# A change to a kernel

A Trainium2 kernel in raw Bass. Each change is traced through the code before it is run; then its result is given, and at the end why.

## The inputs

From the reference program:

~~~python
kernel_name = 'mk_decoder_postln_d1_seqx_r4_ef8fb2'
~~~

The reference program's inputs, by name, type and shape:

~~~text
x: float32 [16, 256, 256]
ctx_1024: float32 [16, 77, 256]
L0_attn_in_w: float32 [512, 256]
L0_attn_in_b: float32 [512]
L0_attn_conv_w: float32 [512, 1, 4]
L0_attn_conv_b: float32 [512]
L0_attn_xp_w: float32 [32, 512]
L0_attn_xp_b: float32 [32]
L0_attn_out_w: float32 [256, 16]
L0_attn_out_b: float32 [256]
L0_xattn_gamma_media: float32 [256]
L0_xattn_beta_media: float32 [256]
L0_xattn_gamma_lat: float32 [256]
L0_xattn_beta_lat: float32 [256]
L0_xattn_Wq: float32 [256, 1024]
L0_xattn_bq: float32 [1024]
L0_xattn_Wkv: float32 [256, 2048]
L0_xattn_bkv: float32 [2048]
L0_xattn_Wo: float32 [1024, 256]
L0_xattn_bo: float32 [256]
L0_ffn_expert_embeddings: float32 [8, 256]
L0_ffn_first_linear: float32 [8, 512, 256]
L0_ffn_second_linear: float32 [8, 256, 512]
~~~

## The kernel

This version passes the check below. Parts that the changes do not touch are left out, as marked.

~~~python
from contextlib import ExitStack
import numpy as np
import concourse.bass as bass
from concourse import mybir
F32 = mybir.dt.float32
F32R = mybir.dt.float32r
U32 = mybir.dt.uint32
ALU = mybir.AluOpType
ACT = mybir.ActivationFunctionType
AX = mybir.AxisListType
P = 128
B, S, D = 16, 256, 256
CTX = 77
H, DH = 8, 128
INNER = H * DH
DI, NST, TAPS = 512, 16, 4
E, I = 8, 512
NTOK = B * S
CAP = NTOK // E
EPS = 1e-5
KD = D // P
NT = S // P
NC = DI // P
KEYS = S + CTX
KCOL = KEYS + KEYS % 2
KT = 3
KROWS = [P, P, CTX]
ROW = D + 4
ST = CAP // P
QSCALE = float(DH) ** -0.5
S0, T0, AVB, WOB, G0 = 0, 2, 4, 5, 6
V_INB, V_CW, V_CB, V_BQ, V_BK, V_BV = 0, 4, 20, 24, 32, 40
V_GM, V_BM, V_GL, V_BL, V_N = 48, 50, 52, 54, 56
UNITS = [
    [("k", 1, "att"), ("v", 1, "att"), ("v", 2, "att")],
    [("k", 2, "att"), ("q", 1, "att"), ("in", 0, "nxt")],
    [("k", 3, "att"), ("in", 1, "nxt"), ("v", 3, "att")],
    [("k", 4, "att"), ("q", 2, "att"), ("v", 4, "att"), ("ctxT", 0, "nxt")],
    [("k", 5, "att"), ("xp", 0, "nxt"), ("v", 5, "att"), ("x2T", 0, "prv")],
    [("k", 6, "att"), ("q", 3, "att"), ("op", 0, "nxt"), ("dots", 0, "prv")],
    [("k", 7, "att"), ("ln", 0, "nxt"), ("ln", 1, "nxt")],
    [("cum", 0, "prv"), ("k", 0, "nxt"), ("q", 0, "nxt"), ("v", 0, "nxt")],
]
FLAT = [u for slot in UNITS for u in slot]
assert len(FLAT) % 2 == 0
def need(eng, sem, value):
    if isinstance(value, int) and value <= 0:
        return
    eng.wait_ge(sem, value)
def at(b, value):
    return isinstance(b, int) and b == value
def build(nc, x, xT, ctxt, in_w, xp_w, out_w, vecs, vec16, Wq, Wkv, Wo, bo, emb, W1, W2, out):
    slots = nc.dram_tensor("slots", (E * CAP + 4 * P, ROW), F32).ap()
    accd = nc.dram_tensor("accd", (NTOK + CAP, D), F32).ap()
    top = ExitStack()
    with top:
        def sb(name, shape, dt=F32, where=top):
            return where.enter_context(nc.sbuf_tensor(name, shape, dt))
        def sem(name):
            return top.enter_context(nc.semaphore(name))
        ps = top.enter_context(nc.psum_tensor("ps", [P, 8, 512], F32))
        ident = sb("ident", [P, P])
        powm = sb("powm", [P, 4])
        one = ExitStack()
        def s1(name, shape, dt=F32):
            return sb(name, shape, dt, one)
# ... lines 67 to 73 left out
        vec = s1("vec", [P, V_N])
# ... lines 75 to 84 left out
        kv_hi = [s1(f"kv_hi{i}", [P, KD, KCOL], F32R) for i in range(2)]
# ... lines 86 to 95 left out
        oT_hi = s1("oT_hi", [P, 2, S], F32R)
        oT_lo = s1("oT_lo", [P, 2, S], F32R)
# ... lines 98 to 103 left out
        hp = s1("hp", [P, NC, S + TAPS - 1])
        cv = s1("cv", [P, NC, S])
        th = s1("th", [P, NC, S])
# ... lines 107 to 114 left out
        lnp = s1("lnp", [P, NT, D])
        x1 = [s1(f"x1_{i}", [P, NT, D]) for i in range(2)]
# ... lines 117 to 126 left out
        full = s1("full", [P, KD, KCOL])
        xb = s1("xb", [P, NT, D])
        c_st = s1("c_st", [P, NT, 6])
        c_mv = s1("c_mv", [P, NT, 2])
        c_vv = s1("c_vv", [P, NT])
        c_rs = s1("c_rs", [P, NT])
        xrow = s1("xrow", [P, NT, ROW])
        x2T = s1("x2T", [P, KD, S])
# ... lines 135 to 153 left out
        def s2(name, shape, dt=F32):
            return sb(name, shape, dt, two)
# ... lines 156 to 172 left out
        LR = 4
        LC = NTOK // (P * LR)
# ... lines 175 to 187 left out
        bvb_set, cvec_mm, cvec_set = sem("bvb_set"), sem("cvec_mm"), sem("cvec_set")
# ... lines 189 to 191 left out
        t_mm, pTh_set, pTl_set, av_mm, oTh_set, oTl_set, wo_mm = (
            sem("t_mm"), sem("pTh_set"), sem("pTl_set"), sem("av_mm"), sem("oTh_set"), sem("oTl_set"), sem("wo_mm"))
        k_mm, kh_set, kl_set = sem("k_mm"), sem("kh_set"), sem("kl_set")
        q_mm, qh_set, ql_set = sem("q_mm"), sem("qh_set"), sem("ql_set")
        v_mm, vh_set, vl_set = sem("v_mm"), sem("vh_set"), sem("vl_set")
        in_mm, hp_set, tap_set, cv_set, th_set, h2_set = (
            sem("in_mm"), sem("hp_set"), sem("tap_set"), sem("cv_set"), sem("th_set"), sem("h2_set"))
        xp_mm, e1_set, ut_set, th2_set, dec_set, gt_set, inp_set, ys_set = (
            sem("xp_mm"), sem("e1_set"), sem("ut_set"), sem("th2_set"), sem("dec_set"), sem("gt_set"),
            sem("inp_set"), sem("ys_set"))
        op_mm, xa_set, ast_set, amv_set, avv_set, ars_set = (
            sem("op_mm"), sem("xa_set"), sem("ast_set"), sem("amv_set"), sem("avv_set"), sem("ars_set"))
        lnp_set, x1p_set, x1_set, ln_mm, lnf_set = (
            sem("lnp_set"), sem("x1p_set"), sem("x1_set"), sem("ln_mm"), sem("lnf_set"))
        xst_set, xmv_set, xvv_set, xrs_set, cxn_set, ctx_mm, cxf_set = (
            sem("xst_set"), sem("xmv_set"), sem("xvv_set"), sem("xrs_set"), sem("cxn_set"), sem("ctx_mm"), sem("cxf_set"))
        kvh_set, kvl_set = sem("kvh_set"), sem("kvl_set")
        xb_set, cst_set, cmv_set, cvv_set, crs_set, x2_set, x2_st = (
            sem("xb_set"), sem("cst_set"), sem("cmv_set"), sem("cvv_set"), sem("crs_set"), sem("x2_set"), sem("x2_st"))
        x2T_mm, x2T_set, dots_mm, m8_set, i8_set, idx_set, mask_set, dd_set, w2u_set, den_set, w1_set = (
            sem("x2T_mm"), sem("x2T_set"), sem("dots_mm"), sem("m8_set"), sem("i8_set"), sem("idx_set"),
            sem("mask_set"), sem("dd_set"), sem("w2u_set"), sem("den_set"), sem("w1_set"))
        route_step, tot_set, cum_mm, seen_set, prod_set, rank_set, slot_set, sc_done = (
            sem("route_step"), sem("tot_set"), sem("cum_mm"), sem("seen_set"), sem("prod_set"), sem("rank_set"),
            sem("slot_set"), sem("sc_done"))
# ... lines 217 to 225 left out
        def need_apart(eng, sem, value):
            need(eng, sem, value)
            if not isinstance(value, int):
                eng.sem_inc(passed, 1)
        def freed(name, idx, b):
            return {
                "k": (kl_set, 8 * b + idx + 1), "q": (ql_set, 4 * b + idx + 1), "v": (vl_set, 6 * b + idx + 1),
                "in": (hp_set, 2 * b + idx + 1), "ctxT": (cxf_set, b + 1), "xp": (inp_set, b + 1),
                "op": (xa_set, b + 1), "ln": (lnf_set, 2 * b + idx + 1), "x2T": (x2T_set, b + 1),
                "dots": (i8_set, 2 * b + 2), "cum": (prod_set, b + 1),
            }[name]
        def batch_of(who, b):
            return {"att": b, "nxt": b + 1, "prv": b - 1}[who]
        def units(slot, have):
            at = sum(len(u) for u in UNITS[:slot])
            return [(*u, at + n) for n, u in enumerate(UNITS[slot]) if u[2] in have]
        def before(place, b, have, had):
            for n in range(place - 2, -1, -2):
                if FLAT[n][2] in have:
                    return freed(FLAT[n][0], FLAT[n][1], batch_of(FLAT[n][2], b))
            for n in range(len(FLAT) - 2 + place % 2, -1, -2):
                if FLAT[n][2] in had:
                    return freed(FLAT[n][0], FLAT[n][1], batch_of(FLAT[n][2], b - 1))
            return None
        def bank(place):
            return ps[:, G0 + place % 2, :]
        def bodies(eng, body):
            nxt, prv, att = {"nxt"}, {"prv"}, {"att"}
            body(-1, 1, nxt, set())
            body(0, 0, att | nxt, nxt)
            with eng.Fori(0, (B - 2) // 2) as i:
                for u in range(2):
                    body(2 * i + 1 + u, (1 + u) % 2, att | nxt | prv, att | nxt if u == 0 else att | nxt | prv)
            body(B - 1, (B - 1) % 2, att | prv, att | nxt | prv)
            body(B, B % 2, prv, att | prv)
        def ap(t):
            return t.bitcast(F32)
# ... lines 263 to 268 left out
        CHUNKS = [(wo_v[:, 4 * c:4 * c + 4, :], 3, c) for c in range(2)]
# ... lines 270 to 272 left out
        def wpart(w, which, k, lo_col, n):
            return w[:, which, 1024 * k + lo_col:1024 * k + lo_col + n]
# ... lines 275 to 298 left out
            def body(b, par, have, had):
                if "nxt" in have and not at(b, -1):
                    a = b + 1
                    need(sp, in_mm, 2 * a)
                    sp.dma_start(xts[:], xT_d[bass.ds(a, 1)].rearrange("o p k s -> (o p) k s")).then_inc(xT_ld, 16)
                    need(sp, cxn_set, a)
                    sp.dma_start(cxs[:], ctxt[bass.ds(a, 1)].rearrange("o p d -> (o p) d")).then_inc(ctx_ld, 16)
                    need(sp, xa_set, a)
                    sp.dma_start(xs[:], x_d[bass.ds(a, 1)].rearrange("o p t d -> (o p) t d")).then_inc(x_ld, 16)
                if "prv" in have:
                    c = b - 1
                    need(sp, x2_set, 2 * c + 2)
                    sp.dma_start(acc_rows[bass.ds(c, 1)].rearrange("o p t d -> (o p) t d"),
                                 xrow[:, :, 0:D]).then_inc(x2_st, 16)
# ... lines 313 to 343 left out
        def _(pe):
            def three(dst, hi1, lo1, hi2, lo2, first, last):
                pe.matmul(dst, hi1, lo2, start=first, stop=False, skip_group_check=True)
                pe.matmul(dst, lo1, hi2, start=False, stop=False, skip_group_check=True)
                return pe.matmul(dst, hi1, hi2, start=False, stop=last, skip_group_check=True)
            def scores(b, h):
                n = 8 * b + h
                need(pe, kl_set, n + 1)
                if h % 2 == 0:
                    need(pe, ql_set, 4 * b + h // 2 + 1)
                need(pe, exp_set, 2 * n)
                for t in range(NT):
                    c = (h % 2) * S + t * P
                    last = three(ps[:, S0 + t, 0:KCOL], q_hi[:, h // 2 % 2, c:c + P], q_lo[:, h // 2 % 2, c:c + P],
                                 k_hi[:, h % 2, :], k_lo[:, h % 2, :], True, True)
                last.then_inc(s_mm, 1)
            def turn(m, ring):
                need(pe, norm_set, 2 * m + 2)
                for j in range(KT):
                    if j == 0:
                        need(pe, pTl_set, 2 * m - 1)
                    if j == 2:
                        need(pe, pTl_set, 2 * m)
                    for t in range(NT):
                        r = KROWS[j]
                        last = pe.transpose(ps[0:r, T0 + j // 2, (j % 2) * S + t * P:(j % 2) * S + t * P + P],
                                            prob[:, ring, t, j * P:j * P + r], ident[:])
                    if j:
                        last.then_inc(t_mm, 1)
            def weighted(m, h, vdone):
                need(pe, pTl_set, 2 * m + 2)
                need(pe, vl_set, vdone)
                need(pe, oTl_set, m)
                for j in range(KT):
                    r, c = KROWS[j], slice(h * DH, (h + 1) * DH)
                    last = three(ps[:, AVB, 0:S], v_hi[0:r, j, c], v_lo[0:r, j, c], pT_hi[0:r, j, :], pT_lo[0:r, j, :],
                                 j == 0, j == KT - 1)
                last.then_inc(av_mm, 1)
            def project(m, h):
                need(pe, oTl_set, m + 1)
                for t in range(NT):
                    c = slice(t * P, (t + 1) * P)
                    last = three(ps[:, WOB, t * D:(t + 1) * D], oT_hi[:, h % 2, c], oT_lo[:, h % 2, c],
                                 w_hi[:, 3, h * D:(h + 1) * D], w_lo[:, 3, h * D:(h + 1) * D],
                                 h == 0 and t == 0, h == H - 1)
                last.then_inc(wo_mm, 1)
            def unit(name, idx, bb, par, g):
# ... lines 391 to 421 left out
                if name == "xp":
                    need(pe, h2_set, 2 * bb + 2)
                    for ct in range(NC):
                        last = pe.matmul(g[0:80, 0:S], xpw[:, ct, :], th[:, ct, :], start=ct == 0, stop=ct == NC - 1)
                    last.then_inc(xp_mm, 1)
                if name == "op":
                    need(pe, ys_set, bb + 1)
# ... lines 429 to 435 left out
                    last.then_inc(ctx_mm, 1)
                if name == "ln":
                    need(pe, lnp_set, 2 * bb + 2)
                    for t in range(NT):
                        last = pe.transpose(g[:, t * P:(t + 1) * P], lnp[:, t, idx * P:(idx + 1) * P], ident[:])
                    last.then_inc(ln_mm, 1)
                if name == "x2T":
                    need(pe, x2_set, 2 * bb + 2)
# ... lines 444 to 470 left out
            def body(b, par, have, had):
                for h in range(H):
                    m = 8 * b + h - 1
                    here = "att" in have
                    prev = here if h else "prv" in have
                    prev2 = here if h > 1 else "prv" in have
                    if here:
                        scores(b, h)
                    if prev:
                        turn(m, (h - 1) % 2)
                    for name, idx, who, place in units(h, have):
                        if free := before(place, b, have, had):
                            need(pe, *free)
                        if at(b, -1) and name == "k":
                            pe.wait_ge(w_lo_set, len(CHUNKS))
                        unit(name, idx, batch_of(who, b), par if who == "att" else 1 - par, bank(place))
                    if at(b, -1) and h == 1:
                        pe.wait_ge(w_lo_set, 2)
                        pe.wait_ge(bvb_set, 1)
                        bvb = cv[:].rearrange("p c s -> p (c s)")
                        for g in range(H):
                            for part in (w_lo, w_hi):
                                pe.matmul(ps[:, AVB, 0:D], bvb[:, g * P:(g + 1) * P],
                                          ap(part[:, 3, g * D:(g + 1) * D]), start=g == 0 and part is w_lo, stop=False)
                        pe.matmul(ps[:, AVB, 0:D], ones[0:1, :], bor[:], start=False, stop=True).then_inc(cvec_mm, 1)
                    if prev:
                        hh = (h - 1) % H
                        bb = b if h else b - 1
                        if at(b, 0) and h == 1:
                            pe.wait_ge(cvec_set, 1)
                        weighted(m, hh, 6 * bb + (3 if hh < 4 else 6))
                    if prev2:
                        if h == 2:
                            need(pe, xb_set, b)
                        project(m - 1, (h - 2) % H)
            bodies(pe, body)
            def rows(e, u, loaded):
                need(pe, xsl_ld[u], loaded)
                need(pe, xtl_set, 2 * e)
                for k in range(KD):
                    for s in range(ST):
                        last = pe.transpose(ps[:, k, s * P:(s + 1) * P], xsl[u][:, s, k * P:(k + 1) * P], ident[:])
                    last.then_inc(xt_mm, 1)
            def inner(e, u):
                need(pe, xtl_set, 2 * e + 2)
                need(pe, wl_set, 2 * e + 2)
                for i in range(I // P):
                    need(pe, hl_set, 4 * e - 3 + i)
                    for k in range(KD):
                        c = slice(k * I + i * P, k * I + (i + 1) * P)
                        last = three(ps[:, 2 + i, :], w1_hi[u][:, c], w1_lo[u][:, c], xs_hi[:, k, :], xs_lo[:, k, :],
                                     k == 0, k == KD - 1)
                    last.then_inc(h_mm, 1)
            def outer(e, u):
                need(pe, hl_set, 4 * e + 4)
                for s in range(ST):
                    if s % 2 == 0:
                        need(pe, yo_set, 4 * e - 2 + s)
                    for i in range(I // P):
                        c = slice(i * D, (i + 1) * D)
                        last = three(ps[:, 6 + s // 2, (s % 2) * D:(s % 2 + 1) * D], h_hi[:, i, s * P:(s + 1) * P],
                                     h_lo[:, i, s * P:(s + 1) * P], w2_hi[u][:, c], w2_lo[u][:, c],
                                     i == 0, i == I // P - 1)
                    if s % 2:
                        last.then_inc(o_mm, 1)
# ... lines 536 to 549 left out
        def _(act):
            IDN = ACT.Identity
            def unit(name, idx, bb, par, g):
                if name == "k":
                    n = 8 * bb + idx
                    need(act, k_mm, n + 1)
                    need(act, s_mm, n - 1)
                    act.activation(k_hi[:, idx % 2, :], g[:, 0:KCOL], IDN,
                                   bias=vec[:, V_BK + idx:V_BK + idx + 1]).then_inc(kh_set, 1)
                if name == "q":
                    n = 4 * bb + idx
                    need(act, q_mm, n + 1)
                    need(act, s_mm, 2 * n - 2)
                    for c in range(2):
                        h = 2 * idx + c
                        last = act.activation(q_hi[:, idx % 2, c * S:(c + 1) * S], g[:, c * S:(c + 1) * S], IDN,
                                              bias=vec[:, V_BQ + h:V_BQ + h + 1])
                    last.then_inc(qh_set, 1)
                if name == "v":
                    j, half = idx % KT, idx // KT
                    need(act, v_mm, 6 * bb + idx + 1)
                    need(act, av_mm, 8 * bb - 4 + 4 * half)
                    act.activation(v_hi[0:KROWS[j], j, half * 512:(half + 1) * 512], g[0:KROWS[j], :],
                                   ACT.Copy).then_inc(vh_set, 1)
                if name == "in":
                    need(act, in_mm, 2 * bb + idx + 1)
                    need(act, cv_set, 2 * bb - 1 + idx)
                    for c in range(2):
                        ct = 2 * idx + c
                        last = act.activation(hp[:, ct, TAPS - 1:], g[:, c * S:(c + 1) * S], IDN,
                                              bias=vec[:, V_INB + ct:V_INB + ct + 1])
                    last.then_inc(hp_set, 1)
                if name == "xp":
                    need(act, xp_mm, bb + 1)
                    act.activation(e1[:], g[0:NST, 0:S], ACT.Exp, bias=v16[:, 0:1], scale=0.5).then_inc(e1_set, 1)
                    need(act, ut_set, bb + 1)
                    act.activation(th2[:], ut[:], ACT.Tanh, scale=0.5).then_inc(th2_set, 1)
                    need(act, e1_set, bb + 1)
                    need(act, ys_set, bb)
                    act.activation(dec[:], e1[:], ACT.Exp, scale=-1.0).then_inc(dec_set, 1)
                if name == "ctxT":
                    need(act, ctx_mm, bb + 1)
                    need(act, kvl_set, 3 * bb - 2)
                    for k in range(KD):
                        last = act.activation(full[:, k, S:KEYS], g[:, k * 80:k * 80 + CTX], IDN,
                                              bias=vec[:, V_BM + k:V_BM + k + 1], scale=vec[:, V_GM + k:V_GM + k + 1])
                    last.then_inc(cxf_set, 1)
                if name == "ln":
                    need(act, ln_mm, 2 * bb + idx + 1)
                    need(act, kvl_set, 3 * bb - 1 + idx)
                    act.activation(full[:, idx, 0:S], g[:, 0:S], IDN, bias=vec[:, V_BL + idx:V_BL + idx + 1],
                                   scale=vec[:, V_GL + idx:V_GL + idx + 1]).then_inc(lnf_set, 1)
                if name == "x2T":
                    need(act, x2T_mm, bb + 1)
                    need(act, dots_mm, bb)
                    act.activation(x2T[:].rearrange("p k s -> p (k s)"), g, ACT.Copy).then_inc(x2T_set, 1)
                if name == "dots":
                    need(act, dd_set, bb + 1)
                    need(act, slot_set, bb)
                    act.activation(w2u[:], dd[:], ACT.Exp).then_inc(w2u_set, 1)
# ... lines 610 to 612 left out
            def body(b, par, have, had):
                for h in range(H):
                    n = 8 * b + h
                    here = "att" in have
                    prev = here if h else "prv" in have
                    if prev:
                        need(act, av_mm, n - 1)
                        need(act, t_mm, 2 * n - 1)
                        act.activation(pT_hi[:, 0:2, :].rearrange("p j s -> p (j s)"), ps[:, T0, :],
                                       ACT.Copy).then_inc(pTh_set, 1)
                        need(act, t_mm, 2 * n)
                        act.activation(pT_hi[0:CTX, 2, :], ps[0:CTX, T0 + 1, 0:S], ACT.Copy).then_inc(pTh_set, 1)
                    if here:
                        need(act, nmx_set, n + 1)
                        need(act, t_mm, 2 * n - 2)
                        for t in range(NT):
                            act.activation(prob[:, h % 2, t, 0:KEYS], ps[:, S0 + t, 0:KEYS], ACT.Exp,
                                           bias=nmx[:, h % 2, t:t + 1], scale=QSCALE,
                                           accum_out=rsum[:, h % 2, t:t + 1]).then_inc(exp_set, 1)
                    if at(b, -1):
                        _, which, half = CHUNKS[h]
                        need(act, raw_ld[h % 2], 16 * (h // 2 + 1))
                        act.activation(w_hi[:, which, 1024 * half:1024 * (half + 1)], raw[:, h % 2, :],
                                       ACT.Copy).then_inc(w_hi_set, 1)
                    for name, idx, who, place in units(h, have):
                        unit(name, idx, batch_of(who, b), par if who == "att" else 1 - par, bank(place))
                    if prev:
                        need(act, av_mm, n)
                        need(act, wo_mm, n - 2)
                        act.activation(oT_hi[:, (h - 1) % 2, :], ps[:, AVB, 0:S], ACT.Copy).then_inc(oTh_set, 1)
                    if h in (2, 3) and "nxt" in have:
                        a, u = b + 1, h - 2
                        need(act, cv_set, 2 * a + u + 1)
                        need(act, xp_mm, a)
                        act.activation(th[:, 2 * u:2 * u + 2, :], cv[:, 2 * u:2 * u + 2, :], ACT.Tanh,
                                       scale=0.5).then_inc(th_set, 1)
            bodies(act, body)
            def parts(e, u):
                need(act, w1r_ld, 16 * e + 16)
                need(act, h_mm, 4 * e - 4)
                act.activation(w1_hi[u][:], w1r[:], ACT.Copy).then_inc(wh_set, 1)
                need(act, w2r_ld, 16 * e + 16)
                need(act, o_mm, 2 * e - 2)
                act.activation(w2_hi[u][:], w2r[:], ACT.Copy).then_inc(wh_set, 1)
            def xparts(e):
                for k in range(KD):
                    need(act, xt_mm, 2 * e + k + 1)
                    need(act, h_mm, 4 * e)
                    act.activation(xs_hi[:, k, :], ps[:, k, :], ACT.Copy).then_inc(xth_set, 1)
            def relu(e):
                for i in range(I // P):
                    need(act, h_mm, 4 * e + i + 1)
                    need(act, o_mm, 2 * e)
                    act.activation(h_hi[:, i, :], ps[:, 2 + i, :], ACT.Relu).then_inc(hh_set, 1)
            def result(e, u):
                need(act, wsl_set, e + 1)
                need(act, add_done, 64 * (e - 1))
                for s in range(ST):
                    if s % 2 == 0:
                        need(act, o_mm, 2 * e + s // 2 + 1)
                    act.activation(yo[u][:, s, :], ps[:, 6 + s // 2, (s % 2) * D:(s % 2 + 1) * D], ACT.Copy,
                                   scale=wsl[u][:, s:s + 1]).then_inc(yo_set, 1)
# ... lines 675 to 702 left out
        def _(dve):
            def minus(dst, src, hi):
                return dve.tensor_tensor(dst, src, ap(hi), ALU.subtract)
            def unit(name, idx, bb, par, g):
# ... lines 707 to 755 left out
                if name == "dots":
# ... lines 757 to 760 left out
                    for t in range(NT):
                        need_apart(dve, m8_set, 2 * bb + t + 1)
                        dve.max_index(i8[:, t, :], m8[:, t, :], g[:, t * E:(t + 1) * E]).then_inc(i8_set, 1)
                    dve.tensor_tensor(dd[:], m8[:, :, 1], m8[:, :, 0], ALU.subtract).then_inc(dd_set, 1)
                    need(dve, i8_set, 2 * bb + 2)
                    dve.tensor_copy(idxf[:], i8[:, :, 0:2]).then_inc(idx_set, 1)
# ... lines 767 to 770 left out
                if name == "cum":
                    need(dve, cum_mm, bb + 1)
                    cum = g[:, 0:NT * E].rearrange("p (t e) -> p t e", e=E)
                    dve.tensor_tensor(prod[:].rearrange("p (t c) e -> p t c e", c=2),
                                      cum.unsqueeze(2).broadcast_to([P, NT, 2, E]), mask[:],
                                      ALU.mult).then_inc(prod_set, 1)
                    need(dve, prod_set, bb + 1)
                    dve.tensor_reduce(rank[:].rearrange("p t c -> p (t c)"), prod[:], AX.X,
                                      ALU.add).then_inc(rank_set, 1)
            def conv(a, u):
                need(dve, hp_set, 2 * a + u + 1)
                for k in range(TAPS):
                    for c in range(2):
                        ct = 2 * u + c
                        w = vec[:, V_CW + 4 * ct + k:V_CW + 4 * ct + k + 1]
                        src = hp[:, ct, k:k + S]
                        if k == 0:
                            op = dve.tensor_scalar(cv[:, ct, :], src, w, vec[:, V_CB + ct:V_CB + ct + 1],
                                                   ALU.mult, ALU.add)
                        else:
                            need(dve, tap_set, 12 * a + 6 * u + 2 * (k - 1) + c + 1)
                            op = dve.scalar_tensor_tensor(out=cv[:, ct, :], in0=src, scalar=w, in1=cv[:, ct, :],
                                                          op0=ALU.mult, op1=ALU.add)
                        if k < TAPS - 1:
                            op.then_inc(tap_set, 1)
                op.then_inc(cv_set, 1)
            def silu(a, u):
                need(dve, th_set, 2 * a + u + 1)
                o = (slice(None), slice(2 * u, 2 * u + 2), slice(None))
                dve.scalar_tensor_tensor(out=th[o], in0=th[o], scalar=1.0, in1=cv[o], op0=ALU.add,
                                         op1=ALU.mult).then_inc(h2_set, 1)
            dve.wait_ge(vec_ld, 16)
            dve.wait_ge(xpr_ld, 16)
# ... lines 804 to 816 left out
            def body(b, par, have, had):
                for h in range(H):
# ... lines 819 to 821 left out
                    if here:
                        need(dve, s_mm, n + 1)
                        dve.tensor_reduce(mx[:, h % 2, :], ps[:, S0:S0 + NT, 0:KEYS], AX.X, ALU.max).then_inc(mx_set, 1)
                        need(dve, mx_set, n + 1)
                        dve.tensor_scalar(nmx[:, h % 2, :], mx[:, h % 2, :], -QSCALE, None,
                                          ALU.mult).then_inc(nmx_set, 1)
                    if prev:
                        need(dve, pTh_set, 2 * n - 1)
                        minus(pT_lo[:, 0:2, :].rearrange("p j s -> p (j s)"), ps[:, T0, :],
                              pT_hi[:, 0:2, :].rearrange("p j s -> p (j s)")).then_inc(pTl_set, 1)
                        need(dve, pTh_set, 2 * n)
                        minus(pT_lo[0:CTX, 2, :], ps[0:CTX, T0 + 1, 0:S], pT_hi[0:CTX, 2, :]).then_inc(pTl_set, 1)
                    if at(b, -1):
                        _, which, half = CHUNKS[h]
                        o = (slice(None), which, slice(1024 * half, 1024 * (half + 1)))
                        need(dve, w_hi_set, h + 1)
                        minus(w_lo[o], raw[:, h % 2, :], w_hi[o]).then_inc(w_lo_set, 1)
                    if h in (3, 4) and "nxt" in have:
                        silu(b + 1, h - 3)
                    todo = units(h, have)
                    for name, idx, who, place in todo[:1]:
                        unit(name, idx, batch_of(who, b), par if who == "att" else 1 - par, bank(place))
                    if here:
                        need(dve, exp_set, 2 * n + 2)
                        dve.reciprocal(rinv[:, h % 2, :], rsum[:, h % 2, :]).then_inc(rinv_set, 1)
                    for name, idx, who, place in todo[1:]:
                        unit(name, idx, batch_of(who, b), par if who == "att" else 1 - par, bank(place))
                    if prev:
                        need(dve, oTh_set, n)
                        minus(oT_lo[:, (h - 1) % 2, :], ps[:, AVB, 0:S], oT_hi[:, (h - 1) % 2, :]).then_inc(oTl_set, 1)
                    if h == 2 and "prv" in have:
                        c = b - 1
                        need(dve, wo_mm, 8 * b)
                        need(dve, x1_set, b)
                        dve.tensor_tensor(xb[:].rearrange("p t d -> p (t d)"), ps[:, WOB, :],
                                          x1[1 - par][:].rearrange("p t d -> p (t d)"), ALU.add).then_inc(xb_set, 1)
                        need(dve, xb_set, b)
                        for t in range(NT):
                            dve.bn_stats(c_st[:, t, :], xb[:, t, :]).then_inc(cst_set, 1)
                        for t in range(NT):
                            need_apart(dve, cst_set, 2 * c + t + 1)
                            dve.bn_aggr(c_mv[:, t, :], c_st[:, t, :]).then_inc(cmv_set, 1)
                        need(dve, cmv_set, 2 * c + 2)
                        dve.tensor_scalar(c_vv[:], c_mv[:, :, 1], EPS, None, ALU.add).then_inc(cvv_set, 1)
                    if h == 3 and "prv" in have:
                        need(dve, crs_set, b)
                        need(dve, x2_st, 16 * (b - 1))
                        need(dve, sc_done, 64 * (b - 1))
                        for t in range(NT):
                            dve.tensor_scalar(xrow[:, t, 0:D], xb[:, t, :], c_mv[:, t, 0:1], c_rs[:, t:t + 1],
                                              ALU.subtract, ALU.mult).then_inc(x2_set, 1)
                    if h in (2, 3) and "nxt" in have:
                        conv(b + 1, h - 2)
                    if h == 2 and "nxt" in have:
                        a = b + 1
                        need(dve, ctx_ld, 16 * a + 16)
# ... lines 878 to 883 left out
                        need(dve, ctx_mm, a)
                        dve.tensor_scalar(cxn[:], cxs[:], x_mv[:, 0:1], x_rs[:], ALU.subtract,
                                          ALU.mult).then_inc(cxn_set, 1)
                    if h == 4 and "nxt" in have:
                        a = b + 1
                        need(dve, cxf_set, a + 1)
                        need(dve, k_mm, 8 * (a - 1))
                        dve.tensor_copy(kv_hi[1 - par][:, :, S:KEYS], full[:, :, S:KEYS]).then_inc(kvh_set, 1)
                    if h == 5 and "nxt" in have:
                        a = b + 1
                        need(dve, ars_set, a + 1)
                        need(dve, ln_mm, 2 * a)
                        for t in range(NT):
                            dve.tensor_scalar(lnp[:, t, :], xa[:, t, :], a_mv[:, t, 0:1], a_rs[:, 1, t:t + 1],
                                              ALU.subtract, ALU.mult).then_inc(lnp_set, 1)
                        for t in range(NT):
                            dve.tensor_scalar(x1[1 - par][:, t, :], xa[:, t, :], a_mv[:, t, 0:1], a_rs[:, 0, t:t + 1],
                                              ALU.subtract, ALU.mult).then_inc(x1p_set, 1)
                    if h == 6 and "nxt" in have:
                        a = b + 1
                        for k in range(KD):
                            need(dve, lnf_set, 2 * a + k + 1)
                            dve.tensor_copy(kv_hi[1 - par][:, k, 0:S], full[:, k, 0:S]).then_inc(kvh_set, 1)
                    if h == 6 and "prv" in have:
                        need(dve, w2u_set, b)
                        dve.tensor_scalar(den[:], w2u[:], 1.0, None, ALU.add).then_inc(den_set, 1)
                        need(dve, den_set, b)
                        dve.reciprocal(wgt[:, :, 0], den[:]).then_inc(w1_set, 1)
                    if at(b, -1) and h == 0:
                        bvb = cv[:].rearrange("p c (g n) -> p (c g) n", n=P)
                        dve.tensor_copy(bvb, vec[:, V_BV:V_BV + H].unsqueeze(2).broadcast_to([P, H, P])
                                        ).then_inc(bvb_set, 1)
                    if at(b, -1) and h == 1:
                        dve.wait_ge(cvec_mm, 1)
                        dve.tensor_copy(cvec[:], ps[:, AVB, 0:D]).then_inc(cvec_set, 1)
            bodies(dve, body)
            def parts(e, u):
                need(dve, wh_set, 2 * e + 1)
                minus(w1_lo[u][:], w1r[:], w1_hi[u][:]).then_inc(wl_set, 1)
                need(dve, wh_set, 2 * e + 2)
                minus(w2_lo[u][:], w2r[:], w2_hi[u][:]).then_inc(wl_set, 1)
            def xparts(e):
                for k in range(KD):
                    need(dve, xth_set, 2 * e + k + 1)
                    minus(xs_lo[:, k, :], ps[:, k, :], xs_hi[:, k, :]).then_inc(xtl_set, 1)
            def relu(e):
                for i in range(I // P):
                    need(dve, hh_set, 4 * e + i + 1)
                    dve.scalar_tensor_tensor(out=h_lo[:, i, :], in0=ps[:, 2 + i, :], scalar=0.0, in1=ap(h_hi[:, i, :]),
                                             op0=ALU.max, op1=ALU.subtract).then_inc(hl_set, 1)
# ... lines 934 to 979 left out
        def _(pool):
# ... lines 981 to 997 left out
            STEPS = 12
# ... lines 999 to 1082 left out
            def add(e, u):
                need(pool, tku_set, e + 1)
                need(pool, add_done, 64 * e)
                for s in range(ST):
                    need_apart(pool, yo_set, 4 * e + s + 1)
                    pool.indirect_dma_start(accd, bass.IndirectOffsetOnAxis(tku[u][:, s:s + 1], 0), yo[u][:, s, :],
                                            None, compute_op=ALU.add).then_inc(add_done, 16)
# ... lines 1090 to 1097 left out
def kernel(**inputs):
# ... lines 1099 to 1101 left out
    def cols(v):
        return v.reshape(-1, P).T
    def blocks(m):
        return m.reshape(-1, P, m.shape[-1]).transpose(1, 0, 2)
# ... lines 1106 to 1131 left out
    for name, a in laid.items():
        a = np.ascontiguousarray(a)
        arrays[f"in_{name}"] = a
        args[name] = nc.dram_tensor(f"in_{name}", a.shape, mybir.dt.from_np(a.dtype), kind="ExternalInput").ap()
    out = nc.dram_tensor("out_0", (NTOK, D), F32, kind="ExternalOutput").ap()
# ... lines 1137 to 1140 left out
~~~

## The check

Each version is built for the chip and then run in the instruction-level simulator with its race detector on. The run must end, and the outputs must be finite and agree with the reference within bounds. A version can fail by a data race, a semaphore race, a deadlock, NaN or inf, wrong values, a read of memory that it has not written, or a refusal by the build. The simulator fills memory that was never written with NaN and refuses most reads of bytes that still belong to an earlier tile.

## Change 1, to the kernel above

~~~diff
--- before.py
+++ after.py
@@ -28,21 +28,21 @@
 ROW = D + 4
 ST = CAP // P
 QSCALE = float(DH) ** -0.5
-S0, T0, AVB, WOB, G0 = 0, 2, 4, 5, 6
+S0, T0, AVB, WOB, G0, NG = 0, 2, 3, 4, 5, 3
 V_INB, V_CW, V_CB, V_BQ, V_BK, V_BV = 0, 4, 20, 24, 32, 40
 V_GM, V_BM, V_GL, V_BL, V_N = 48, 50, 52, 54, 56
 UNITS = [
-    [("k", 1, "att"), ("v", 1, "att"), ("v", 2, "att")],
-    [("k", 2, "att"), ("q", 1, "att"), ("in", 0, "nxt")],
-    [("k", 3, "att"), ("in", 1, "nxt"), ("v", 3, "att")],
+    [("k", 1, "att"), ("v", 1, "att"), ("v", 2, "att"), ("in", 0, "nxt")],
+    [("k", 2, "att"), ("q", 1, "att"), ("in", 1, "nxt")],
+    [("k", 3, "att"), ("v", 3, "att")],
     [("k", 4, "att"), ("q", 2, "att"), ("v", 4, "att"), ("ctxT", 0, "nxt")],
-    [("k", 5, "att"), ("xp", 0, "nxt"), ("v", 5, "att"), ("x2T", 0, "prv")],
+    [("k", 5, "att"), ("v", 5, "att"), ("xp", 0, "nxt"), ("x2T", 0, "prv")],
     [("k", 6, "att"), ("q", 3, "att"), ("op", 0, "nxt"), ("dots", 0, "prv")],
-    [("k", 7, "att"), ("ln", 0, "nxt"), ("ln", 1, "nxt")],
+    [("k", 7, "att"), ("ln", 0, "nxt")],
     [("cum", 0, "prv"), ("k", 0, "nxt"), ("q", 0, "nxt"), ("v", 0, "nxt")],
 ]
 FLAT = [u for slot in UNITS for u in slot]
-assert len(FLAT) % 2 == 0
+assert len(FLAT) % NG == 0
 def need(eng, sem, value):
     if isinstance(value, int) and value <= 0:
         return
@@ -231,7 +231,7 @@
             return {
                 "k": (kl_set, 8 * b + idx + 1), "q": (ql_set, 4 * b + idx + 1), "v": (vl_set, 6 * b + idx + 1),
                 "in": (hp_set, 2 * b + idx + 1), "ctxT": (cxf_set, b + 1), "xp": (inp_set, b + 1),
-                "op": (xa_set, b + 1), "ln": (lnf_set, 2 * b + idx + 1), "x2T": (x2T_set, b + 1),
+                "op": (xa_set, b + 1), "ln": (lnf_set, 2 * b + 2), "x2T": (x2T_set, b + 1),
                 "dots": (i8_set, 2 * b + 2), "cum": (prod_set, b + 1),
             }[name]
         def batch_of(who, b):
@@ -240,15 +240,15 @@
             at = sum(len(u) for u in UNITS[:slot])
             return [(*u, at + n) for n, u in enumerate(UNITS[slot]) if u[2] in have]
         def before(place, b, have, had):
-            for n in range(place - 2, -1, -2):
+            for n in range(place - NG, -1, -NG):
                 if FLAT[n][2] in have:
                     return freed(FLAT[n][0], FLAT[n][1], batch_of(FLAT[n][2], b))
-            for n in range(len(FLAT) - 2 + place % 2, -1, -2):
+            for n in range(len(FLAT) - NG + place % NG, -1, -NG):
                 if FLAT[n][2] in had:
                     return freed(FLAT[n][0], FLAT[n][1], batch_of(FLAT[n][2], b - 1))
             return None
         def bank(place):
-            return ps[:, G0 + place % 2, :]
+            return ps[:, G0 + place % NG, :]
         def bodies(eng, body):
             nxt, prv, att = {"nxt"}, {"prv"}, {"att"}
             body(-1, 1, nxt, set())
@@ -364,6 +364,7 @@
                         need(pe, pTl_set, 2 * m - 1)
                     if j == 2:
                         need(pe, pTl_set, 2 * m)
+                        need(pe, oTl_set, m)
                     for t in range(NT):
                         r = KROWS[j]
                         last = pe.transpose(ps[0:r, T0 + j // 2, (j % 2) * S + t * P:(j % 2) * S + t * P + P],
@@ -436,8 +437,10 @@
                     last.then_inc(ctx_mm, 1)
                 if name == "ln":
                     need(pe, lnp_set, 2 * bb + 2)
-                    for t in range(NT):
-                        last = pe.transpose(g[:, t * P:(t + 1) * P], lnp[:, t, idx * P:(idx + 1) * P], ident[:])
+                    for k in range(KD):
+                        for t in range(NT):
+                            last = pe.transpose(g[:, k * S + t * P:k * S + (t + 1) * P],
+                                                lnp[:, t, k * P:(k + 1) * P], ident[:])
                     last.then_inc(ln_mm, 1)
                 if name == "x2T":
                     need(pe, x2_set, 2 * bb + 2)
@@ -476,6 +479,8 @@
                     prev2 = here if h > 1 else "prv" in have
                     if here:
                         scores(b, h)
+                    if at(b, 0) and h == 1:
+                        pe.wait_ge(cvec_set, 1)
                     if prev:
                         turn(m, (h - 1) % 2)
                     for name, idx, who, place in units(h, have):
@@ -487,7 +492,7 @@
                     if at(b, -1) and h == 1:
                         pe.wait_ge(w_lo_set, 2)
                         pe.wait_ge(bvb_set, 1)
-                        bvb = cv[:].rearrange("p c s -> p (c s)")
+                        bvb = th[:].rearrange("p c s -> p (c s)")
                         for g in range(H):
                             for part in (w_lo, w_hi):
                                 pe.matmul(ps[:, AVB, 0:D], bvb[:, g * P:(g + 1) * P],
@@ -496,8 +501,6 @@
                     if prev:
                         hh = (h - 1) % H
                         bb = b if h else b - 1
-                        if at(b, 0) and h == 1:
-                            pe.wait_ge(cvec_set, 1)
                         weighted(m, hh, 6 * bb + (3 if hh < 4 else 6))
                     if prev2:
                         if h == 2:
@@ -573,7 +576,7 @@
                                    ACT.Copy).then_inc(vh_set, 1)
                 if name == "in":
                     need(act, in_mm, 2 * bb + idx + 1)
-                    need(act, cv_set, 2 * bb - 1 + idx)
+                    need(act, cv_set, 4 * bb - 2 + 2 * idx)
                     for c in range(2):
                         ct = 2 * idx + c
                         last = act.activation(hp[:, ct, TAPS - 1:], g[:, c * S:(c + 1) * S], IDN,
@@ -595,10 +598,12 @@
                                               bias=vec[:, V_BM + k:V_BM + k + 1], scale=vec[:, V_GM + k:V_GM + k + 1])
                     last.then_inc(cxf_set, 1)
                 if name == "ln":
-                    need(act, ln_mm, 2 * bb + idx + 1)
-                    need(act, kvl_set, 3 * bb - 1 + idx)
-                    act.activation(full[:, idx, 0:S], g[:, 0:S], IDN, bias=vec[:, V_BL + idx:V_BL + idx + 1],
-                                   scale=vec[:, V_GL + idx:V_GL + idx + 1]).then_inc(lnf_set, 1)
+                    need(act, ln_mm, bb + 1)
+                    need(act, kvl_set, 3 * bb)
+                    for k in range(KD):
+                        act.activation(full[:, k, 0:S], g[:, k * S:(k + 1) * S], IDN,
+                                       bias=vec[:, V_BL + k:V_BL + k + 1],
+                                       scale=vec[:, V_GL + k:V_GL + k + 1]).then_inc(lnf_set, 1)
                 if name == "x2T":
                     need(act, x2T_mm, bb + 1)
                     need(act, dots_mm, bb)
@@ -615,6 +620,14 @@
                     n = 8 * b + h
                     here = "att" in have
                     prev = here if h else "prv" in have
+                    if h in (2, 4) and "nxt" in have:
+                        a, u = b + 1, h // 2 - 1
+                        need(act, cv_set, 4 * a + 2 * u + 2)
+                        need(act, xp_mm, a)
+                        if at(b, -1):
+                            act.wait_ge(cvec_mm, 1)
+                        act.activation(th[:, 2 * u:2 * u + 2, :], cv[:, 2 * u:2 * u + 2, :], ACT.Tanh,
+                                       scale=0.5).then_inc(th_set, 1)
                     if prev:
                         need(act, av_mm, n - 1)
                         need(act, t_mm, 2 * n - 1)
@@ -640,12 +653,6 @@
                         need(act, av_mm, n)
                         need(act, wo_mm, n - 2)
                         act.activation(oT_hi[:, (h - 1) % 2, :], ps[:, AVB, 0:S], ACT.Copy).then_inc(oTh_set, 1)
-                    if h in (2, 3) and "nxt" in have:
-                        a, u = b + 1, h - 2
-                        need(act, cv_set, 2 * a + u + 1)
-                        need(act, xp_mm, a)
-                        act.activation(th[:, 2 * u:2 * u + 2, :], cv[:, 2 * u:2 * u + 2, :], ACT.Tanh,
-                                       scale=0.5).then_inc(th_set, 1)
             bodies(act, body)
             def parts(e, u):
                 need(act, w1r_ld, 16 * e + 16)
@@ -777,23 +784,19 @@
                     need(dve, prod_set, bb + 1)
                     dve.tensor_reduce(rank[:].rearrange("p t c -> p (t c)"), prod[:], AX.X,
                                       ALU.add).then_inc(rank_set, 1)
-            def conv(a, u):
-                need(dve, hp_set, 2 * a + u + 1)
+            def conv(a, ct):
+                need(dve, hp_set, 2 * a + ct // 2 + 1)
                 for k in range(TAPS):
-                    for c in range(2):
-                        ct = 2 * u + c
-                        w = vec[:, V_CW + 4 * ct + k:V_CW + 4 * ct + k + 1]
-                        src = hp[:, ct, k:k + S]
-                        if k == 0:
-                            op = dve.tensor_scalar(cv[:, ct, :], src, w, vec[:, V_CB + ct:V_CB + ct + 1],
-                                                   ALU.mult, ALU.add)
-                        else:
-                            need(dve, tap_set, 12 * a + 6 * u + 2 * (k - 1) + c + 1)
-                            op = dve.scalar_tensor_tensor(out=cv[:, ct, :], in0=src, scalar=w, in1=cv[:, ct, :],
-                                                          op0=ALU.mult, op1=ALU.add)
-                        if k < TAPS - 1:
-                            op.then_inc(tap_set, 1)
-                op.then_inc(cv_set, 1)
+                    w = vec[:, V_CW + 4 * ct + k:V_CW + 4 * ct + k + 1]
+                    src = hp[:, ct, k:k + S]
+                    if k == 0:
+                        op = dve.tensor_scalar(cv[:, ct, :], src, w, vec[:, V_CB + ct:V_CB + ct + 1],
+                                               ALU.mult, ALU.add)
+                    else:
+                        need(dve, tap_set, 12 * a + 3 * ct + k)
+                        op = dve.scalar_tensor_tensor(out=cv[:, ct, :], in0=src, scalar=w, in1=cv[:, ct, :],
+                                                      op0=ALU.mult, op1=ALU.add)
+                    op.then_inc(tap_set if k < TAPS - 1 else cv_set, 1)
             def silu(a, u):
                 need(dve, th_set, 2 * a + u + 1)
                 o = (slice(None), slice(2 * u, 2 * u + 2), slice(None))
@@ -836,25 +839,36 @@
                         o = (slice(None), which, slice(1024 * half, 1024 * (half + 1)))
                         need(dve, w_hi_set, h + 1)
                         minus(w_lo[o], raw[:, h % 2, :], w_hi[o]).then_inc(w_lo_set, 1)
-                    if h in (3, 4) and "nxt" in have:
-                        silu(b + 1, h - 3)
+                    if h in (2, 4) and "nxt" in have:
+                        silu(b + 1, h // 2 - 1)
+                    if h == 1 and "nxt" in have:
+                        conv(b + 1, 0)
+                    if h == 2 and "prv" in have:
+                        c = b - 1
+                        need(dve, wo_mm, 8 * b)
+                        need(dve, x1_set, b)
+                        dve.tensor_tensor(xb[:].rearrange("p t d -> p (t d)"), ps[:, WOB, :],
+                                          x1[1 - par][:].rearrange("p t d -> p (t d)"), ALU.add).then_inc(xb_set, 1)
+                    if h == 3 and "prv" in have:
+                        need(dve, crs_set, b)
+                        need(dve, x2_st, 16 * (b - 1))
+                        need(dve, sc_done, 64 * (b - 1))
+                        for t in range(NT):
+                            dve.tensor_scalar(xrow[:, t, 0:D], xb[:, t, :], c_mv[:, t, 0:1], c_rs[:, t:t + 1],
+                                              ALU.subtract, ALU.mult).then_inc(x2_set, 1)
+                    if h == 4 and "nxt" in have:
+                        a = b + 1
+                        need(dve, cxf_set, a + 1)
+                        need(dve, k_mm, 8 * (a - 1))
+                        dve.tensor_copy(kv_hi[1 - par][:, :, S:KEYS], full[:, :, S:KEYS]).then_inc(kvh_set, 1)
                     todo = units(h, have)
                     for name, idx, who, place in todo[:1]:
                         unit(name, idx, batch_of(who, b), par if who == "att" else 1 - par, bank(place))
                     if here:
                         need(dve, exp_set, 2 * n + 2)
                         dve.reciprocal(rinv[:, h % 2, :], rsum[:, h % 2, :]).then_inc(rinv_set, 1)
-                    for name, idx, who, place in todo[1:]:
-                        unit(name, idx, batch_of(who, b), par if who == "att" else 1 - par, bank(place))
-                    if prev:
-                        need(dve, oTh_set, n)
-                        minus(oT_lo[:, (h - 1) % 2, :], ps[:, AVB, 0:S], oT_hi[:, (h - 1) % 2, :]).then_inc(oTl_set, 1)
                     if h == 2 and "prv" in have:
                         c = b - 1
-                        need(dve, wo_mm, 8 * b)
-                        need(dve, x1_set, b)
-                        dve.tensor_tensor(xb[:].rearrange("p t d -> p (t d)"), ps[:, WOB, :],
-                                          x1[1 - par][:].rearrange("p t d -> p (t d)"), ALU.add).then_inc(xb_set, 1)
                         need(dve, xb_set, b)
                         for t in range(NT):
                             dve.bn_stats(c_st[:, t, :], xb[:, t, :]).then_inc(cst_set, 1)
@@ -863,15 +877,13 @@
                             dve.bn_aggr(c_mv[:, t, :], c_st[:, t, :]).then_inc(cmv_set, 1)
                         need(dve, cmv_set, 2 * c + 2)
                         dve.tensor_scalar(c_vv[:], c_mv[:, :, 1], EPS, None, ALU.add).then_inc(cvv_set, 1)
-                    if h == 3 and "prv" in have:
-                        need(dve, crs_set, b)
-                        need(dve, x2_st, 16 * (b - 1))
-                        need(dve, sc_done, 64 * (b - 1))
-                        for t in range(NT):
-                            dve.tensor_scalar(xrow[:, t, 0:D], xb[:, t, :], c_mv[:, t, 0:1], c_rs[:, t:t + 1],
-                                              ALU.subtract, ALU.mult).then_inc(x2_set, 1)
-                    if h in (2, 3) and "nxt" in have:
-                        conv(b + 1, h - 2)
+                    for name, idx, who, place in todo[1:]:
+                        unit(name, idx, batch_of(who, b), par if who == "att" else 1 - par, bank(place))
+                    if prev:
+                        need(dve, oTh_set, n)
+                        minus(oT_lo[:, (h - 1) % 2, :], ps[:, AVB, 0:S], oT_hi[:, (h - 1) % 2, :]).then_inc(oTl_set, 1)
+                    if h in (1, 2, 3) and "nxt" in have:
+                        conv(b + 1, h)
                     if h == 2 and "nxt" in have:
                         a = b + 1
                         need(dve, ctx_ld, 16 * a + 16)
@@ -884,23 +896,18 @@
                         need(dve, ctx_mm, a)
                         dve.tensor_scalar(cxn[:], cxs[:], x_mv[:, 0:1], x_rs[:], ALU.subtract,
                                           ALU.mult).then_inc(cxn_set, 1)
-                    if h == 4 and "nxt" in have:
-                        a = b + 1
-                        need(dve, cxf_set, a + 1)
-                        need(dve, k_mm, 8 * (a - 1))
-                        dve.tensor_copy(kv_hi[1 - par][:, :, S:KEYS], full[:, :, S:KEYS]).then_inc(kvh_set, 1)
                     if h == 5 and "nxt" in have:
                         a = b + 1
                         need(dve, ars_set, a + 1)
-                        need(dve, ln_mm, 2 * a)
+                        need(dve, ln_mm, a)
                         for t in range(NT):
                             dve.tensor_scalar(lnp[:, t, :], xa[:, t, :], a_mv[:, t, 0:1], a_rs[:, 1, t:t + 1],
                                               ALU.subtract, ALU.mult).then_inc(lnp_set, 1)
+                    if h == 6 and "nxt" in have:
+                        a = b + 1
                         for t in range(NT):
                             dve.tensor_scalar(x1[1 - par][:, t, :], xa[:, t, :], a_mv[:, t, 0:1], a_rs[:, 0, t:t + 1],
                                               ALU.subtract, ALU.mult).then_inc(x1p_set, 1)
-                    if h == 6 and "nxt" in have:
-                        a = b + 1
                         for k in range(KD):
                             need(dve, lnf_set, 2 * a + k + 1)
                             dve.tensor_copy(kv_hi[1 - par][:, k, 0:S], full[:, k, 0:S]).then_inc(kvh_set, 1)
@@ -910,7 +917,7 @@
                         need(dve, den_set, b)
                         dve.reciprocal(wgt[:, :, 0], den[:]).then_inc(w1_set, 1)
                     if at(b, -1) and h == 0:
-                        bvb = cv[:].rearrange("p c (g n) -> p (c g) n", n=P)
+                        bvb = th[:].rearrange("p c (g n) -> p (c g) n", n=P)
                         dve.tensor_copy(bvb, vec[:, V_BV:V_BV + H].unsqueeze(2).broadcast_to([P, H, P])
                                         ).then_inc(bvb_set, 1)
                     if at(b, -1) and h == 1:
~~~

### Trace

1. Hunks, in order.
- Constants: AVB 4→3, WOB 5→4, G0 6→5, NG=3. Unit banks become 5, 6, 7; `UNITS` is rearranged and the two `ln` units become one.
- `freed("ln")` becomes `lnf_set, 2 * b + 2`; `before` and `bank` step by NG.
- PE: `turn` adds `need(pe, oTl_set, m)` at j==2; `ln` transposes all KD into one bank with one `ln_mm`; the `cvec_set` wait moves ahead of `turn`; `bvb` moves from `cv` to `th`.
- ACT: `in` waits `cv_set, 4 * bb - 2 + 2 * idx`; `ln` does both k; tanh moves to the top of h=2 and h=4, with a `cvec_mm` wait at b=-1.
- DVE: `conv` per ct; silu at h 2 and 4; the xb add, xrow and the context `kv_hi` copy move before the units; statistics move between units; x1 moves to h=6; `ln_mm, a`; `bvb` in `th`.

2. Bank map. S0 holds 0 and 1; `T0 + j // 2` gives 2 for j=0,1 and 3 for j=2. AVB is also 3, columns 0:256 in both uses. So the third transposed key block and the weighted sum share bytes. WOB is 4, the unit banks are 5 to 7, and 7 is the last of eight banks.

3. Can `turn(m)` j=2 overwrite a weighted sum still being read? `weighted(m-1)` writes bank 3; ACT copies oT_hi after `av_mm`; DVE subtracts after `oTh_set` and increments `oTl_set` to m. The new wait `need(pe, oTl_set, m)` stands before the j=2 transposes, so both readers have finished. For m=8: oTl 8 is produced by DVE at the end of body 1's slot 0, and `turn(8)` runs in slot 1.

4. The reverse: `weighted(m)` writes bank 3 after `need(pe, pTl_set, 2 * m + 2)`. That count comes from DVE's subtraction of `ps[0:CTX, T0 + 1, 0:S]`, itself after ACT's `pTh_set`. The first matmul has `start=True`, which by the Trainium skill's PSUM page clears the bank's bits, so the transposed data is not added in. ACT and DVE cannot collide there either: each DVE read of bank 3 follows its ACT read by semaphore, and no new ACT read starts before `turn`'s t_mm, which follows oTl.

5. For m=0 the oTl value is 0 and skipped. Bank 3 then holds cvec, read by DVE at b=-1, h=1. `if at(b, 0) and h == 1: pe.wait_ge(cvec_set, 1)` now precedes `turn`. That closes it.

6. Does the oTl wait make a cycle? oTl m needs DVE's end of slot h-1, ACT's end of slot h-1, and PE's `weighted` in slot h-1. All precede PE's slot h. No cycle.

7. Unit ring. Slot lengths are 4+3+2+4+4+4+2+4 = 27, divisible by 3, so bank by place stays consistent across bodies. Places: k1 0, v1 1, v2 2, in0 3, k2 4, q1 5, in1 6, k3 7, v3 8, k4 9, q2 10, v4 11, ctxT 12, k5 13, v5 14, xp 15, x2T 16, k6 17, q3 18, op 19, dots 20, k7 21, ln 22, cum 23, k0 24, q0 25, v0 26.
   - Place 0 in body b: no n in range, then n = 24, k0, `batch_of("nxt", b-1)` = b, kl 8b+1. Right.
   - Place 25 in a middle body: n=22, ln, lnf 2(b+1)+2, both ACT reads done.
   - Body -1: nxt places 3, 6, 12, 15, 24 on bank 5; 19, 22, 25 on bank 6; 26 on bank 7. First of each returns None, correctly.
   - Body B: place 16 searches 25, 22, 19 (nxt, not in had), then 16, x2T of the previous body. The att place 13 came earlier, so this is the latest user.

8. `ln` counts. g columns k*256 + t*128 end at 512, one full bank. `ln_mm` rises by one a batch; ACT waits bb+1; DVE's lnp rewrite waits `ln_mm, a`. ACT waits `kvl_set, 3 * bb`: all three kvl increments of batches below bb, protecting both k slices of `full`. lnf still rises by two, and DVE waits 2a+k+1.

9. Conv counts. For ct, three tap increments: before k the count is 12a+3ct+k, exactly the wait. a=0, ct=3, k=3: 12. a=1, ct=0, k=1: 13. cv_set rises four per batch. `in` idx 0 waits 4bb-2, meaning ct 0 and 1 of bb-1; idx 1 waits 4bb. Tanh u waits 4a+2u+2, exactly its two tiles. DVE order conv(0), conv(1), conv(2), conv(3) matches.

10. Could conv(b+1,0) at DVE h=1 wait for ever? It needs hp 2a+1 from ACT's slot 0, behind in_mm of PE's slot 0, whose bank 5 was freed by k1's kl in DVE's slot 0. The xT load is gated by `in_mm, 2 * a`, from the previous body, and SP's earlier `x2_set` wait is met at the previous body's h=3. It proceeds.

11. Tanh and silu. ACT h=2 top needs DVE's end of h=1; DVE's silu at h=2 needs that tanh. ACT h=4 needs conv 3 at DVE h=3; silu u=1 follows at h=4, before `xp` in slot 4 asks `h2_set, 2 * bb + 2`. Next batch's conv writes cv after silu on the same in-order engine, and silu has waited for tanh's read.

12. Is `bvb` in `th` safe? DVE writes it at h=0; PE reads after `bvb_set`; ACT's first tanh into `th` waits `cvec_mm`. PE's cvec needs w_lo 2, from DVE h=1's chunk before conv. The size is 4*256 = 1024 = 8*128. All ordered.

13. Moved DVE blocks. The xb add at h=2 waits wo_mm 8b, which is PE's end of h=1: that needs pTl 16b+2, vl 6b+3 and oTl 8b, all issued by DVE before h=2. Context copy at h=4 needs cxf from ACT's slot 3. xrow at h=3 needs crs from cvv at h=2, still ahead of the xvv chain. x1 at h=6 reads xa and a_rs before the next `op` on DVE; its x1_set consumer is in the following bodies. The pool's lines are left out, so its order rests unseen.

14. `xp` after v5 keeps the same order on all engines. q3 (bank 5) waits xp's inp_set, given in DVE's slot 4; the exact last read of that bank is in omitted lines. Phase two's inner writes banks 2 to 5 only after xtl, issued by DVE after its phase-one reads.

15. Weighing. No printed line breaks. The riskiest new access is `turn`'s j=2 write into AVB's bank, closed by `need(pe, oTl_set, m)` and, for the first head, by `cvec_set`. The remaining risk is a pool wait order in omitted lines. The forecast is that the version will pass.

Verdict before the run: it passes the check (chance of passing: 83 in 100).

### Result

The version passed the check.

## Why change 1 passed

A near version failed with a data race:

~~~text
RaceCondition: Single-core race (core 0)
WRITE(cv) without proper synchronization with prior op WRITE(cv) which is DVE instruction #12, but this WRITE is only synchronized with DVE instructions through #10.
Prior Instruction I-4306 : DVE TensorCopy out=[dt.float32@cv_set:[[1024, 128], [1, 1024]]] in=[dt.float32@vec_set+40:[[56, 128], [1, 8], [0, 128]]]  update:S[bvb_set]++1
[cut]
~~~

From that version to this one:

~~~diff
--- before.py
+++ after.py
@@ -493,5 +493,5 @@
                         pe.wait_ge(w_lo_set, 2)
                         pe.wait_ge(bvb_set, 1)
-                        bvb = cv[:].rearrange("p c s -> p (c s)")
+                        bvb = th[:].rearrange("p c s -> p (c s)")
                         for g in range(H):
                             for part in (w_lo, w_hi):
@@ -625,4 +625,6 @@
                         need(act, cv_set, 4 * a + 2 * u + 2)
                         need(act, xp_mm, a)
+                        if at(b, -1):
+                            act.wait_ge(cvec_mm, 1)
                         act.activation(th[:, 2 * u:2 * u + 2, :], cv[:, 2 * u:2 * u + 2, :], ACT.Tanh,
                                        scale=0.5).then_inc(th_set, 1)
@@ -916,5 +918,5 @@
                         dve.reciprocal(wgt[:, :, 0], den[:]).then_inc(w1_set, 1)
                     if at(b, -1) and h == 0:
-                        bvb = cv[:].rearrange("p c (g n) -> p (c g) n", n=P)
+                        bvb = th[:].rearrange("p c (g n) -> p (c g) n", n=P)
                         dve.tensor_copy(bvb, vec[:, V_BV:V_BV + H].unsqueeze(2).broadcast_to([P, H, P])
                                         ).then_inc(bvb_set, 1)
~~~

The fragile place is the scratch for `bvb`. At b=-1, h=0, DVE broadcasts `vec` into it, and PE reads it for `cvec` at h=1. Before change 1, `conv` first ran at h=2, after DVE's `dve.wait_ge(cvec_mm, 1)` at the end of h=1; that wait protected `cv`.

The change puts `conv(b + 1, 0)` and `conv(b + 1, 1)` at h=1, ahead of that wait, with only `hp_set` as `conv`'s own wait before the first write. The near version kept `bvb` in `cv`. Its message names I-4306, the TensorCopy with `S[bvb_set]++1`, and a later write of `cv` synchronized only through #10, not #12. The later writer is cut off; likely it is conv's first `tensor_scalar`. So the message decides the race detector's rule: two DVE writes of the same bytes need a wait or an explicit drain between them, not just queue order. By the code, PE's reads of `bvb` were unordered with that write as well.

With `bvb` in `th`, the next writer is ACT's tanh. `act.wait_ge(cvec_mm, 1)` orders it after PE's last `bvb` matmul, and PE waited on `bvb_set`. `cv_set` 2 alone would not show this, because conv 0 and 1 are issued before DVE waits on `cvec_mm`. Silu writes `th` only after `th_set`. On the chip: not run.

The trace in hindsight. The forecast was right. Step 12 decided it: copy, `bvb_set`, PE reads, `cvec_mm`, tanh, with 4*256 = 8*128 = 1024 columns. It did not say what leaving `bvb` in `cv` would break. Step 4 leaves out one hand-over of bank 3: ACT's `oT_hi` read after DVE's `pT_lo` read is held by `av_mm`, which follows the `pTl_set` wait in `weighted`, and not by the next `turn`'s `t_mm`. Step 11 closes conv's rewrite of `cv` with "same in-order engine", a thin reason; a chain closes it: `h2_set`, PE's `xp`, the next `in_mm`, `hp_set`. Step 8's three `kvl_set` increments, step 13's xvv, crs and pool order, and step 14's `inp_set` and last bank read rest on left-out lines. The pass settles those for the simulator only.

To carry over. When work moves to an earlier slot, list the waits it used to follow, and check every buffer it writes for one-time setup use, including a write by the same DVE queue that no semaphore orders before it.
